# A change to a kernel

A Trainium2 kernel in raw Bass. Each change is traced through the code before it is run; then its result is given, and at the end why.

## The inputs

From the reference program:

~~~python
kernel_name = 'mk_decoder_postln_d1_seqx_r8_d43e91'
~~~

The reference program's inputs, by name, type and shape:

~~~text
x: float32 [8, 128, 256]
ctx_2048: float32 [8, 128, 256]
L0_attn_W: float32 [512, 256]
L0_attn_b: float32 [512]
L0_xattn_time_decay: float32 [256]
L0_xattn_time_first: float32 [256]
L0_ffn_W_up: float32 [1024, 256]
L0_ffn_b_up: float32 [1024]
L0_ffn_W_down: float32 [128, 1024]
L0_ffn_b_down: float32 [128]
L0_ffn_W_q: float32 [1024, 128]
L0_ffn_keys: float32 [8, 45, 2, 64]
L0_ffn_down_embed: float32 [2048, 128]
L0_ffn_up_embed: float32 [2048, 256]
~~~

## The kernel

This version passes the check below. Parts that the changes do not touch are left out, as marked.

~~~python
from contextlib import ExitStack
import concourse.bass as bass
from concourse import mybir
F32 = mybir.dt.float32
BF16 = mybir.dt.bfloat16
I32 = mybir.dt.int32
U32 = mybir.dt.uint32
ALU = mybir.AluOpType
ACT = mybir.ActivationFunctionType
AX_X = mybir.AxisListType.X
P = 128
def seq(which, *names):
    out = []
    for n in names:
        out.append((which, n) if isinstance(n, str) else (which, *n))
    return out
def rng(name, a, b):
    return [(name, i) for i in range(a, b)]
def gat(a, b):
    o = []
    for i in range(a, b):
        o += [("gather", i)]
        if i:
            o += [("gather_sum", i - 1)]
    if b == 8:
        o += [("gather_sum", 7)]
    return o
def spr(n):
    return [("rowT", n)] * (n >= 2) + [("wcols", n), ("spread", 2 * n), ("spread", 2 * n + 1)]
MIX_CHAIN = seq("m", "load", "attn", ("mean", 0), ("var", 0), "wkv1", "wkv2", "wkv3", ("mean", 1), ("var", 1),
          *rng("up", 0, 4), "down", "query", ("sim", 0), ("sim", 1), ("best", 0), ("best", 1))
MIX = MIX_CHAIN + seq("m", *rng("z", 0, 8), "choose", "rows")
EXP = seq("e", "slots", "keep", *rng("zrest", 0, 4), "col", ("rowT", 0), *rng("row", 0, 4), ("rowT", 1), *gat(0, 8), "weigh",
          *spr(0), *spr(1), *spr(2), *spr(3), ("outp", 0), ("outp", 1), ("out_stats", 0), ("out_stats", 1), ("out_norm", 0), ("out_norm", 1), "store")
BODY = (seq("m", "load", "attn") + seq("e", "slots", "keep", ("zrest", 0), ("zrest", 1), "col")
        + seq("m", ("mean", 0)) + seq("e", ("zrest", 2), ("zrest", 3), ("rowT", 0)) + seq("m", ("var", 0))
        + seq("e", ("rowT", 1)) + seq("m", "wkv1") + seq("e", *rng("row", 0, 4), *gat(0, 2)) + seq("m", "wkv2")
        + seq("e", *gat(2, 4)) + seq("m", "wkv3")+ seq("e", *gat(4, 6)) + seq("m", ("mean", 1)) + seq("e", *gat(6, 8))
        + seq("m", ("var", 1)) + seq("e", "weigh", ("wcols", 0), ("wcols", 1)) + seq("m", *rng("up", 0, 4))
# ... lines 40 to 42 left out
def decoder_kernel(nc, xT_in, ctxT_in, attn_WT, attn_b, time_decay, time_first, W_upT, b_up, W_downT, b_down,
                   W_qT, keys_T, down_embed_T, up_embed, out, a_scratch):
    D, TOK = xT_in.shape
    T = out.shape[1]
    KC = D // P
    PAR = 2
    GT = PAR * T
    GROUPS = TOK // GT
    SEQ = KC * PAR
    CROSS = W_upT.shape[1]
    CC = CROSS // P
    QC = W_qT.shape[1] // P
    HH, DK, PH, NK = keys_T.shape
    HEADS = QC
    HALVES = 2
    K8 = 8
    SLOTS = HEADS * K8
    NB = 16
    NROW = P
    BANKP = 16
    NBANK = T // BANKP
    NQ = 4
    QP = T // NQ
    EPS = 1e-5
    NEG = -1e38
    half_rows = (slice(0, SLOTS), slice(SLOTS, 2 * SLOTS))
    assert 2 * SLOTS == P and PAR * NB * BANKP == 512 and D == 256
    with ExitStack() as ctx:
        def sb(name, shape, dt):
            return ctx.enter_context(nc.sbuf_tensor(name, shape, dt))
        def sem(name):
            return ctx.enter_context(nc.semaphore(name))
        wa = sb("wa", [P, KC, 2 * D], F32)
        ba = sb("ba", [P, 2 * KC], F32)
        ba_half = sb("ba_half", [P, 2 * KC], F32)
        decay = sb("decay", [P, KC], F32)
        first = sb("first", [P, KC], F32)
        w_neg = sb("w_neg", [P, KC], F32)
        wup = sb("wup", [P, KC, CROSS], F32)
        bup = sb("bup", [P, CC], F32)
        bup_half = sb("bup_half", [P, CC], F32)
        wdn = sb("wdn", [P, CC, P], F32)
        bdn = sb("bdn", [P, 1], F32)
        wq = sb("wq", [P, QC * P], F32)
        keys = sb("keys", [P, PH, HH * NK], F32)
        deT = sb("deT", [P, NROW, NB], F32)
        ue = sb("ue", [P, NB, D], F32)
        ident = sb("ident", [P, P], F32)
        mean_w = sb("mean_w", [P, P], F32)
        row_id = sb("row_id", [P, 1], F32)
        iota_a = sb("iota_a", [P, NROW // 2, QP], BF16)
        iota8 = sb("iota8", [P, K8], F32)
        minus_half = sb("minus_half", [P, 1], F32)
        eps = sb("eps", [P, 1], F32)
        half = sb("half", [P, 1], F32)
        start_pat = sb("start_pat", [P, SEQ, T], F32)
        decay_pat = sb("decay_pat", [P, SEQ, T], F32)
        warm = sb("warm", [P, 1], F32)
        xT = sb("xT", [P, KC, GT], F32)
        vT = sb("vT", [P, KC, GT], F32)
        gates = sb("gates", [P, SEQ, T], F32)
# ... lines 104 to 106 left out
        W = KC * GT
        aa = sb("aa", [P, W + 1], F32)
# ... lines 109 to 113 left out
        eb = scr[:, 0:2 * W]
        ea = scr[:, 2 * W:4 * W]
        uk = scr[:, 4 * W:5 * W]
        q = scr[:, 5 * W:6 * W]
        kv = scr[:, 6 * W:7 * W]
        num = scr[:, 7 * W:8 * W]
# ... lines 120 to 122 left out
        bb = sb("bb", [P, W + 1], F32)
# ... lines 124 to 127 left out
        NS = PAR * SLOTS
# ... lines 129 to 149 left out
        Z = sb("Z", [P, NB, GT], F32)
        Zr = sb("Zr", [P, NB, GT], F32)
        A = Zr[:, :, :].rearrange("p b (r t) -> p r b t", r=PAR)
# ... lines 153 to 157 left out
        wcol = sb("wcol", [P, 2, 3, PAR * NB, QP], BF16)
# ... lines 159 to 165 left out
        Z_hi = Z[:, :, :].bitcast(BF16).rearrange("p b (t e) -> p b t e", e=2)
        Zr_hi = Zr[:, :, :].bitcast(BF16).rearrange("p b (t e) -> p b t e", e=2)
        bank = [ctx.enter_context(nc.psum_tensor(f"bank{i}", [P, 512], F32)) for i in range(8)]
        ps_pair = (bank[1], bank[2])
        ps_out = (bank[0], bank[1])
        ps_ring = (bank[3], bank[4], bank[6], bank[7])
        ps_ln = bank[5]
        s_x = sem("x_loaded")
        s_ctx = sem("ctx_loaded")
        s_w = [sem(f"weights_loaded{i}") for i in range(6)]
        s_const = sem("constants_ready")
        s_cst_pool = sem("pool_constants")
        s_neg = sem("decay_exp")
        s_params = sem("params_ready")
        s_gv = sem("gates_values_ready")
        s_setup = sem("decay_rate_ready")
# ... lines 182 to 185 left out
        s_cen = sem("centred_ready")
        s_sq = sem("squares_ready")
        s_var = sem("variance_ready")
        s_ve = sem("variance_eps_ready")
        s_rstd = sem("rstd_ready")
        s_ln = sem("ln_ready")
        s_pmax = sem("running_max_ready")
# ... lines 193 to 196 left out
        s_eb = sem("update_factors_ready")
        s_eax = sem("output_exponents_ready")
        s_ea = sem("output_factors_ready")
        s_up = sem("up_ready")
        s_act_h = sem("tanh_h_ready")
        s_h1 = sem("h1_ready")
        s_down = sem("down_ready")
# ... lines 204 to 218 left out
        s_zst = sem("z_stored")
        s_zr = sem("z_rest_ready")
# ... lines 221 to 230 left out
        s_out = sem("out_ready")
# ... lines 232 to 234 left out
        s_store = sem("out_stored")
        BASE, DMA_BASE = 1, 16
        primed = (s_keep, s_y, s_slotT, s_abpT, s_zst, s_g, s_a, s_ast, s_out, s_ob)
        def emit(eng, pieces, restart=None):
            def run(order, mix, exp):
                for which, name, *arg in order:
                    if name in pieces:
                        pieces[name](mix if which == "m" else exp, *arg)
                if restart:
                    restart()
            run(MIX, 0, None)
            with eng.Fori(0, GROUPS - 1) as g:
                run(BODY, g + 1, g)
            run(EXP, None, GROUPS - 1)
        block = ctx.enter_context(nc.Block())
        @block.sync
        def _(sp):
            sp.dma_start(wa[:, :, :], attn_WT.rearrange("(k p) d -> p k d", p=P)).then_inc(s_w[0], 16)
            sp.dma_start(ba[:, :], attn_b).then_inc(s_w[0], 16)
            sp.dma_start(decay[:, :], time_decay).then_inc(s_w[1], 16)
            sp.dma_start(first[:, :], time_first).then_inc(s_w[1], 16)
            sp.dma_start(bup[:, :], b_up).then_inc(s_w[1], 16)
            sp.dma_start(wup[:, :, :], W_upT.rearrange("(k p) d -> p k d", p=P)).then_inc(s_w[2], 16)
            sp.dma_start(wdn[:, :, :], W_downT.rearrange("(k p) d -> p k d", p=P)).then_inc(s_w[3], 16)
            sp.dma_start(bdn[:, :], b_down).then_inc(s_w[3], 16)
            sp.dma_start(wq[:, :], W_qT).then_inc(s_w[4], 16)
            sp.wait_ge(s_cst_pool, 2)
            for hh in range(HH):
                sp.dma_start(keys[hh * DK:(hh + 1) * DK, :, hh * NK:(hh + 1) * NK], keys_T[hh]).then_inc(s_w[4], 16)
            sp.dma_start(deT[:, :, :].rearrange("p a b -> p (a b)"), down_embed_T).then_inc(s_w[5], 16)
            sp.dma_start(ue[:, :, :].rearrange("p b d -> p (b d)"),
                         up_embed.rearrange("(a b) d -> a (b d)", b=NB)).then_inc(s_w[5], 16)
            def rows(g):
                sp.wait_ge(s_abp, g + 1)
                sp.dma_start(a_scratch[bass.ds(g, 1), :, :].rearrange("o t s -> t (o s)"), a16[:, :]).then_inc(s_scr, 16)
                sp.wait_ge(s_g, g * NBANK + BASE)
                sp.wait_ge(s_scr, g * 16 + 16)
                sp.dma_start(oh_row[:, :, :].rearrange("p t s -> p (t s)"),
                             a_scratch[bass.ds(g, 1), :, :].rearrange("o t s -> o (t s)").broadcast_to([P, T * P])
                             ).then_inc(s_ib, 16)
            def store(g):
                sp.wait_ge(s_ob, g * PAR + PAR + BASE)
                sp.dma_start(out.rearrange("(g r) t d -> g t r d", r=PAR)[bass.ds(g, 1)].rearrange("o t r d -> (o t) r d"),
                             ob[:, :, :]).then_inc(s_store, 16)
            emit(sp, dict(rows=rows, store=store))
            sp.wait_ge(s_store, 16 * GROUPS + DMA_BASE)
        @block.gpsimd
        def _(pool):
            for s in primed:
                pool.sem_inc(s, BASE)
            pool.sem_inc(s_store, DMA_BASE)
            nc.gpsimd.memset(keys[:, :, :], 0.0).then_inc(s_cst_pool, 1)
            nc.gpsimd.memset(ident[:, :], 0.0).then_inc(s_cst_pool, 1)
            nc.gpsimd.memset(minus_half[:, :], -0.5)
            nc.gpsimd.memset(eps[:, :], EPS)
            nc.gpsimd.memset(half[:, :], 0.5)
            nc.gpsimd.memset(mean_w[:, :], 1.0 / D)
            nc.gpsimd.memset(wcol[:, :, :, :, :], 0.0)
            nc.gpsimd.memset(pmax[:, 0:1], 0.0)
            nc.gpsimd.memset(aa[:, 0:1], 0.0)
            nc.gpsimd.memset(bb[:, 0:1], 0.0)
            nc.gpsimd.memset(gates[:, :, 0:1], 0.0)
            nc.gpsimd.memset(start_pat[:, :, :], 0.0).then_inc(s_cst_pool, 1)
            pool.wait_ge(s_cst_pool, 3)
            nc.gpsimd.memset(start_pat[:, :, 0:1], NEG)
            nc.gpsimd.iota(row_id[:, :], [[0, 1]], base=0, channel_multiplier=1, allow_small_or_imprecise_dtypes=True)
            nc.gpsimd.iota(iota8[:, :], [[1, K8]], base=0, channel_multiplier=0, allow_small_or_imprecise_dtypes=True)
            nc.gpsimd.iota(iota_a[:, :, :], [[1, NROW // 2], [0, QP]], base=0, channel_multiplier=0,
                           allow_small_or_imprecise_dtypes=True)
            nc.gpsimd.affine_select(out=ident[:, :], in_=ident[:, :], compare_op=ALU.not_equal, fill=1.0,
                                    base=0, pattern=[[-1, P]], channel_multiplier=1).then_inc(s_const, 1)
            def load(g):
                pool.wait_ge(s_y, g * 2 + BASE)
                cols = bass.ds(g * GT, GT)
                pool.dma_start(xT[:, :, :], xT_in.rearrange("(k p) t -> p k t", p=P)[:, :, cols]).then_inc(s_x, 16)
                pool.dma_start(vT[:, :, :], ctxT_in.rearrange("(k p) t -> p k t", p=P)[:, :, cols]).then_inc(s_ctx, 16)
            def wkv1(g):
                pool.wait_ge(s_pmax, g + 1)
                nc.gpsimd.tensor_tensor(pt[:, :], pmax[:, 0:W], start_pat[:, :, :].rearrange("p s t -> p (s t)"),
                                        ALU.add).then_inc(s_pt, 1)
            def zrest(g, n):
                c = slice(n * NB // NQ, (n + 1) * NB // NQ)
                pool.wait_ge(s_zr, g * NQ + n + 1)
                nc.gpsimd.tensor_tensor(Z_hi[:, c, :, 0], Zr[:, c, :], Zr_hi[:, c, :, 1],
                                        ALU.subtract).then_inc(s_zl, 1)
            emit(pool, dict(load=load, wkv1=wkv1, zrest=zrest))
        @block.scalar
        def _(act):
            act.wait_ge(s_w[1], 48)
            act.wait_ge(s_w[0], 32)
            nc.scalar.activation(w_neg[:, :], decay[:, :], ACT.Exp)
            nc.scalar.mul(ba_half[:, :], ba[:, :], 0.5)
            nc.scalar.mul(bup_half[:, :], bup[:, :], 0.5).then_inc(s_neg, 1)
            act.wait_ge(s_neg, 1)
            act.wait_ge(s_const, 1)
            act.wait_ge(s_w[3], 32)
            def attn(g):
                act.wait_ge(s_params, g * 2 + 1)
                for k in range(KC):
                    last = nc.scalar.activation(tanh_gv[:, k * GT:(k + 1) * GT], ps_ring[0][:, k * GT:(k + 1) * GT], ACT.Tanh,
                                                bias=ba_half[:, k:k + 1], scale=0.5)
                last.then_inc(s_tanh, 1)
                act.wait_ge(s_params, g * 2 + 2)
                for k in range(KC):
                    last = nc.scalar.activation(tanh_gv[:, W + k * GT:W + (k + 1) * GT],
                                                ps_ring[1][:, k * GT:(k + 1) * GT], ACT.Tanh,
                                                bias=ba[:, KC + k:KC + k + 1])
                act.wait_ge(s_tanh, g + 1)
                nc.scalar.activation(gates[:, :, 1:T], tanh_gv[:, 0:W].rearrange("p (s t) -> p s t", t=T)[:, :, 1:T],
                                     ACT.Identity, bias=half[:, 0:1], scale=0.5).then_inc(s_gv, 1)
            def mean(g, n):
                act.wait_ge(s_cen, g * 2 + n + 1)
                nc.scalar.activation(sq[:, :, :], (x1, x2)[n][:, :, :], ACT.Square).then_inc(s_sq, 1)
            def var(g, n):
                act.wait_ge(s_var, g * 2 + n + 1)
                nc.scalar.activation(rstd[:, :], ps_ln[:, GT:2 * GT], ACT.Sqrt, bias=eps[:, 0:1]).then_inc(s_rstd, 1)
            def wkv1(g):
                act.wait_ge(s_ln, g * 2 + 1)
                for c in range(KC):
                    last = nc.scalar.activation(uk[:, c * GT:(c + 1) * GT], x1[:, c, :], ACT.Identity,
                                                bias=first[:, c:c + 1])
                last.then_inc(s_uk, 1)
                act.wait_ge(s_ebx, g + 1)
                nc.scalar.activation(eb, eb, ACT.Exp).then_inc(s_eb, 1)
                act.wait_ge(s_eax, g + 1)
                nc.scalar.activation(ea, ea, ACT.Exp).then_inc(s_ea, 1)
            def keep(g):
                act.wait_ge(s_ln, g * 2 + 2)
                act.wait_ge(s_out, g * PAR + BASE)
                nc.scalar.copy(x2keep[:, :, :], x2[:, :, :]).then_inc(s_keep, 1)
            def up(g, j):
                act.wait_ge(s_up, g * (CC // 2) + j + 1)
                for c in (2 * j, 2 * j + 1):
                    ps = ps_ring[j][:, (c % 2) * GT:(c % 2 + 1) * GT]
                    nc.scalar.activation(hz[:, c, :], ps, ACT.Identity, bias=bup_half[:, c:c + 1], scale=0.5)
                    last = nc.scalar.activation(h1[:, c, :], ps, ACT.Tanh, bias=bup_half[:, c:c + 1], scale=0.5)
                last.then_inc(s_act_h, 1)
            def down(g):
                act.wait_ge(s_down, g + 1)
                nc.scalar.activation(hT[:, :], ps_ln[:, 0:GT], ACT.Identity, bias=bdn[:, 0:1]).then_inc(s_h, 1)
            def query(g):
                for j in range(QC // 2):
                    act.wait_ge(s_q, g * (QC // 2) + j + 1)
                    nc.scalar.copy(qT[:, 2 * j:2 * j + 2, :].rearrange("p c t -> p (c t)"),
                                   ps_ring[j][:, :]).then_inc(s_qT, 1)
            def z(g, n):
                act.wait_ge(s_z, g * NBANK + n + 1)
                if n == 0:
                    act.wait_ge(s_g, g * NBANK + BASE)
                nc.scalar.copy(Z[:, 2 * n:2 * n + 2, :].rearrange("p b t -> p (b t)"),
                               ps_ring[n % 4][:, :]).then_inc(s_zst, 1)
            def choose(g):
                act.wait_ge(s_top, g + 1)
                nc.scalar.activation(esc[:, :, :], esc[:, :, :], ACT.Exp).then_inc(s_esc, 1)
            def slots(g):
                act.wait_ge(s_abpT, g + 1 + BASE)
                nc.scalar.copy(aT[:, :], ps_ln[:, 0:T])
                nc.scalar.copy(bT[:, :], ps_ln[:, T:2 * T])
                nc.scalar.copy(pT[:, :], ps_ln[:, 2 * T:3 * T]).then_inc(s_slotT, 1)
            def weigh(g):
                act.wait_ge(s_m, g + 1)
                nc.scalar.activation(tw[:, :], zs[:, :], ACT.Tanh).then_inc(s_tw, 1)
            def spread(g, n):
                act.wait_ge(s_a, g * NBANK + n + 1 + BASE)
                nc.scalar.copy(A[:, :, :, n * BANKP:(n + 1) * BANKP].rearrange("p r b t -> p t r b"),
                               ps_pair[n % 2][:, :].rearrange("p (t r b) -> p t r b", t=BANKP, r=PAR)
                               ).then_inc(s_ast, 1)
            def out_stats(g, r):
                if r == PAR - 1:
                    act.wait_ge(s_vo, g * PAR + PAR)
                    nc.scalar.activation(vo[:, :], mv[:, :, 1], ACT.Sqrt, bias=eps[:, 0:1]).then_inc(s_ro, 1)
# ... lines 406 to 408 left out
        def _(dve):
            carriers = [0]
            def carry_wait():
                nc.vector.memset(spare[:, carriers[0]:carriers[0] + 1], 0.0)
                carriers[0] += 1
            def stepper(step_sem, per_group):
                count = [0]
                def step(g, ins, before_plain=False):
                    count[0] += 1
                    ins.then_inc(step_sem, 1)
                    dve.wait_ge(step_sem, g * per_group + count[0])
                    if before_plain:
                        carry_wait()
                def restart():
                    assert count[0] in (0, per_group), count[0]
                    count[0] = 0
                return step, restart
            mix_step, mix_restart = stepper(s_mix_step, 26)
            exp_step, exp_restart = stepper(s_exp_step, 9)
            def flat2(t):
                return t[:, :, :].rearrange("p k t -> p (k t)")
            def mean(g, n):
                dve.wait_ge(s_mean, g * 2 + n + 1)
                nc.vector.tensor_tensor((x1, x2)[n][:, :, :], y[:, :, :],
                                        ps_ln[:, 0:GT].unsqueeze(1).broadcast_to([P, KC, GT]),
                                        ALU.subtract).then_inc(s_cen, 1)
            def var(g, n):
                d = (x1, x2)[n]
                dve.wait_ge(s_cen, g * 2 + n + 1)
                dve.wait_ge(s_rstd, g * 2 + n + 1)
                mix_step(g, nc.vector.reciprocal(rstd[:, :], rstd[:, :]))
                nc.vector.tensor_tensor(d[:, :, :], d[:, :, :], rstd[:, :].unsqueeze(1).broadcast_to([P, KC, GT]),
                                        ALU.mult).then_inc(s_ln, 1)
            def attn(g):
                dve.wait_ge(s_gv, g + 1)
                mix_step(g, nc.vector.tensor_tensor_scan(flat2(y), gates[:, :, :].rearrange("p s t -> p (s t)"),
                                                         tanh_gv[:, W:2 * W], 0.0, ALU.mult, ALU.add))
                nc.vector.tensor_tensor(y[:, :, :], y[:, :, :], xT[:, :, :], ALU.add).then_inc(s_y, 1)
            k = flat2(x1)
            def wkv1(g):
                dve.wait_ge(s_ln, g * 2 + 1)
                nc.vector.tensor_tensor_scan(pmax[:, 1:W + 1], decay_pat[:, :, :].rearrange("p s t -> p (s t)"),
                                             k, 0.0, ALU.add, ALU.max).then_inc(s_pmax, 1)
                dve.wait_ge(s_pmax, g + 1)
                nc.vector.tensor_tensor(eb[:, W:2 * W], k, pmax[:, 1:W + 1], ALU.subtract)
                dve.wait_ge(s_pt, g + 1)
                for c in range(KC):
                    last = nc.vector.scalar_tensor_tensor(
                        eb[:, c * GT:(c + 1) * GT], pt[:, c * GT:(c + 1) * GT], w_neg[:, c:c + 1],
                        pmax[:, 1 + c * GT:1 + (c + 1) * GT], ALU.add, ALU.subtract)
                last.then_inc(s_ebx, 1)
                dve.wait_ge(s_ebx, g + 1)
                dve.wait_ge(s_uk, g + 1)
                mix_step(g, nc.vector.tensor_tensor(q, pt[:, :], uk, ALU.max))
                nc.vector.tensor_tensor(ea[:, 0:W], pt[:, :], q, ALU.subtract)
                nc.vector.tensor_tensor(ea[:, W:2 * W], uk, q, ALU.subtract).then_inc(s_eax, 1)
            def wkv2(g):
                dve.wait_ge(s_eb, g + 1)
                dve.wait_ge(s_ctx, g * 16 + 16)
                mix_step(g, nc.vector.tensor_tensor(kv, eb[:, W:2 * W], flat2(vT), ALU.mult))
                dve.wait_ge(s_keep, g + BASE)
                nc.vector.tensor_tensor_scan(aa[:, 1:W + 1], eb[:, 0:W], kv, 0.0, ALU.mult, ALU.add)
                nc.vector.tensor_tensor_scan(bb[:, 1:W + 1], eb[:, 0:W], eb[:, W:2 * W], 0.0, ALU.mult, ALU.add)
            def wkv3(g):
                dve.wait_ge(s_ea, g + 1)
                mix_step(g, nc.vector.tensor_tensor(num, ea[:, W:2 * W], flat2(vT), ALU.mult))
                nc.vector.tensor_tensor(uk, ea[:, 0:W], aa[:, 0:W], ALU.mult)
                mix_step(g, nc.vector.tensor_tensor(den, ea[:, 0:W], bb[:, 0:W], ALU.mult))
                nc.vector.tensor_tensor(num, num, uk, ALU.add)
                mix_step(g, nc.vector.tensor_tensor(den, den, ea[:, W:2 * W], ALU.add))
                mix_step(g, nc.vector.reciprocal(den, den))
                mix_step(g, nc.vector.tensor_tensor(num, num, den, ALU.mult))
                nc.vector.tensor_tensor(flat2(y), num, k, ALU.add).then_inc(s_y, 1)
            def up(g, j):
                dve.wait_ge(s_act_h, g * (CC // 2) + j + 1)
                c = slice(2 * j, 2 * j + 2)
                nc.vector.scalar_tensor_tensor(h1[:, c, :], h1[:, c, :], 1.0, hz[:, c, :],
                                               ALU.add, ALU.mult).then_inc(s_h1, 1)
            def halves_best(g, r):
                dve.wait_ge(s_sim, g * PAR + r + 1)
# ... lines 489 to 500 left out
            def choose(g):
# ... lines 502 to 540 left out
                nc.vector.tensor_tensor(abp[:, 2, :].rearrange("p (s k) -> p s k", k=K8), esc[:, :, :],
                                        esum[:, :].unsqueeze(2).broadcast_to([P, PAR * HEADS, K8]),
                                        ALU.mult).then_inc(s_abp, 1)
            def rowT(g, n):
                dve.wait_ge(s_a, g * NBANK + max(n - 1, 0) * 2 + BASE)
                for hf, src in ((0, aT), (1, aT_hi)):
                    last = nc.vector.tensor_tensor(
                        oh_rowT[:, n % 2, hf * NROW // 2:(hf + 1) * NROW // 2, :],
                        src[:, n * QP:(n + 1) * QP].unsqueeze(1).broadcast_to([P, NROW // 2, QP]),
                        iota_a[:, :, :], ALU.is_equal)
                last.then_inc(s_ohrT, 1)
            def col(g):
                dve.wait_ge(s_slotT, g + 1 + BASE)
                dve.wait_ge(s_a, g * NBANK + BASE)
                nc.vector.tensor_scalar(aT_hi[:, :], aT[:, :], -float(NROW // 2), None, ALU.add)
                for n in range(NQ):
                    last = nc.vector.tensor_tensor(
                        oh_col[:, :, n * QP:(n + 1) * QP],
                        bT[:, n * QP:(n + 1) * QP].unsqueeze(1).broadcast_to([P, NB, QP]),
                        iota_a[:, 0:NB, :], ALU.is_equal)
                exp_step(g, last)
            def zrest(g, n):
                if n == 0:
                    dve.wait_ge(s_out, g * PAR + BASE)
                c = slice(n * NB // NQ, (n + 1) * NB // NQ)
                dve.wait_ge(s_zst, g * NBANK + 2 * n + 2 + BASE)
                nc.vector.tensor_tensor(Zr[:, c, :], Z[:, c, :], Z_hi[:, c, :, 1], ALU.subtract).then_inc(s_zr, 1)
            def row(g, n):
                dve.wait_ge(s_ib, g * 16 + 16)
                o = oh_row[:, n * QP:(n + 1) * QP, :]
                nc.vector.tensor_scalar(o, o, row_id[:, 0:1], None, ALU.is_equal).then_inc(s_ohr, 1)
            def gather(g, n):
                dve.wait_ge(s_g, g * NBANK + n + 1 + BASE)
                if n >= 2:
                    dve.wait_ge(s_gsum, g * NBANK + n - 1)
                ps = ps_pair[n % 2][:, :].rearrange("p (t r b) -> p t r b", t=BANKP, r=PAR)
                for r, rows in enumerate(half_rows):
                    last = nc.vector.tensor_tensor(
                        zsel[rows, n % 2, :, :], ps[rows, :, r, :],
                        oh_col[rows, :, n * BANKP:(n + 1) * BANKP].rearrange("p b t -> p t b"), ALU.mult)
                last.then_inc(s_gused, 1)
            def gather_sum(g, n):
                dve.wait_ge(s_gused, g * NBANK + n + 1)
                nc.vector.tensor_reduce(zs[:, n * BANKP:(n + 1) * BANKP], zsel[:, n % 2, :, :], AX_X,
                                        ALU.add).then_inc(s_gsum, 1)
            def weigh(g):
                dve.wait_ge(s_gsum, g * NBANK + NBANK)
                nc.vector.scalar_tensor_tensor(zs[:, :], zs[:, :], 0.5, pT[:, :], ALU.mult, ALU.mult).then_inc(s_m, 1)
                dve.wait_ge(s_tw, g + 1)
                exp_step(g, nc.vector.scalar_tensor_tensor(wr[:, 0, :], tw[:, :], 1.0, zs[:, :], ALU.add, ALU.mult))
                exp_step(g, nc.vector.tensor_copy(w3[:, 0, :], wr[:, 0, :]))
                exp_step(g, nc.vector.tensor_tensor(wr[:, 1, :], wr[:, 0, :], w3[:, 0, :], ALU.subtract))
                exp_step(g, nc.vector.tensor_copy(w3[:, 1, :], wr[:, 1, :]))
                exp_step(g, nc.vector.tensor_tensor(w3[:, 2, :], wr[:, 1, :], w3[:, 1, :], ALU.subtract))
# ... lines 595 to 603 left out
            def out_stats(g, r):
                dve.wait_ge(s_out, g * PAR + r + 1 + BASE)
                exp_step(g, nc.vector.bn_stats(stats[:, r, :], ps_out[r][:, 0:D]), True)
                nc.vector.bn_aggr(mv[:, r, :], stats[:, r, :]).then_inc(s_vo, 1)
            def out_norm(g, r):
                if r == 0:
                    dve.wait_ge(s_ro, g + 1)
                    exp_step(g, nc.vector.reciprocal(vo[:, :], vo[:, :]))
                dve.wait_ge(s_store, g * 16 + DMA_BASE)
                nc.vector.tensor_scalar(ob[:, r, :], ps_out[r][:, 0:D], mv[:, r, 0:1], vo[:, r:r + 1],
                                        ALU.subtract, ALU.mult).then_inc(s_ob, 1)
            dve.wait_ge(s_const, 1)
            dve.wait_ge(s_neg, 1)
            nc.vector.tensor_scalar(w_neg[:, :], w_neg[:, :], -1.0, None, ALU.mult).then_inc(s_setup, 1)
            dve.wait_ge(s_setup, 1)
            for c in range(KC):
                sl = slice(c * PAR, (c + 1) * PAR)
                nc.vector.tensor_scalar(decay_pat[:, sl, :], start_pat[:, sl, :], w_neg[:, c:c + 1], None, ALU.add)
            def restart():
                mix_restart()
                exp_restart()
            emit(dve, dict(attn=attn, mean=mean, var=var, wkv1=wkv1, wkv2=wkv2, wkv3=wkv3, up=up, best=halves_best,
                           choose=choose, rowT=rowT, col=col, zrest=zrest, row=row, gather=gather,
                           gather_sum=gather_sum, weigh=weigh, wcols=wcols, out_stats=out_stats, out_norm=out_norm), restart)
        @block.tensor
        def _(pe):
            def mm(out_, lhsT, rhs, start, stop):
                return nc.tensor.matmul(out_, lhsT, rhs, start=start, stop=stop)
            pe.wait_ge(s_const, 1)
            pe.wait_ge(s_w[0], 32)
            pe.wait_ge(s_w[2], 16)
            pe.wait_ge(s_w[3], 32)
            pe.wait_ge(s_w[4], 48)
            pe.wait_ge(s_w[5], 32)
            def attn(g):
                pe.wait_ge(s_x, g * 16 + 16)
                pe.wait_ge(s_zst, g * NBANK + BASE)
                for d in range(2 * KC):
                    for k in range(KC):
                        last = mm(ps_ring[d // KC][:, (d % KC) * GT:(d % KC + 1) * GT],
                                  wa[:, k, d * P:(d + 1) * P], xT[:, k, :], k == 0, k == KC - 1)
                    if d % KC == KC - 1:
                        last.then_inc(s_params, 1)
            def mean(g, n):
                pe.wait_ge(s_slotT, g + BASE)
                pe.wait_ge(s_y, g * 2 + n + 1 + BASE)
                for k in range(KC):
                    last = mm(ps_ln[:, 0:GT], mean_w[:, :], y[:, k, :], k == 0, k == KC - 1)
                last.then_inc(s_mean, 1)
            def var(g, n):
                pe.wait_ge(s_sq, g * 2 + n + 1)
                for k in range(KC):
                    last = mm(ps_ln[:, GT:2 * GT], mean_w[:, :], sq[:, k, :], k == 0, k == KC - 1)
                last.then_inc(s_var, 1)
            def up(g, j):
                pe.wait_ge(s_ln, g * 2 + 2)
                for c in (2 * j, 2 * j + 1):
                    for k in range(KC):
                        last = mm(ps_ring[j][:, (c % 2) * GT:(c % 2 + 1) * GT],
                                  wup[:, k, c * P:(c + 1) * P], x2[:, k, :], k == 0, k == KC - 1)
                last.then_inc(s_up, 1)
            def down(g):
                for c in range(CC):
                    if c % 2 == 0:
                        pe.wait_ge(s_h1, g * (CC // 2) + c // 2 + 1)
                    last = mm(ps_ln[:, 0:GT], wdn[:, c, :], h1[:, c, :], c == 0, c == CC - 1)
                last.then_inc(s_down, 1)
            def query(g):
                pe.wait_ge(s_h, g + 1)
                for c in range(QC):
                    last = mm(ps_ring[c // 2][:, (c % 2) * GT:(c % 2 + 1) * GT],
                              wq[:, c * P:(c + 1) * P], hT[:, :], True, True)
                    if c % 2:
                        last.then_inc(s_q, 1)
            def sim(g, r):
                pe.wait_ge(s_qT, g * (QC // 2) + QC // 2)
                for c in range(QC):
                    hf, hp = c // (QC // 2), c % (QC // 2)
                    last = mm(ps_ring[2 * r + hf][:, hp * HH * NK:(hp + 1) * HH * NK],
                              qT[:, c, r * T:(r + 1) * T], keys[:, c, :], True, True)
                last.then_inc(s_sim, 1)
            def z(g, n):
                if n == 0:
                    pe.wait_ge(s_simused, g * PAR + PAR)
                if n >= 4:
                    pe.wait_ge(s_zst, g * NBANK + n - 3 + BASE)
                for j in range(2):
                    last = mm(ps_ring[n % 4][:, j * GT:(j + 1) * GT], deT[:, :, 2 * n + j], hT[:, :], True, True)
                last.then_inc(s_z, 1)
            def slots(g):
                pe.wait_ge(s_abp, g + 1)
                for i in range(3):
                    last = nc.tensor.transpose(ps_ln[:, i * T:(i + 1) * T], abp[:, i, :], ident[:, :])
                last.then_inc(s_abpT, 1)
            def gather(g, n):
                if n == 0:
                    pe.wait_ge(s_zl, g * NQ + NQ)
                    pe.wait_ge(s_ast, g * NBANK + BASE)
                    pe.wait_ge(s_ob, g * PAR + BASE)
# ... lines 703 to 741 left out
def kernel(x, ctx_2048, L0_attn_W, L0_attn_b, L0_xattn_time_decay, L0_xattn_time_first, L0_ffn_W_up, L0_ffn_b_up,
# ... lines 743 to 746 left out
    def lay(a):
        return np.ascontiguousarray(a)
    def cols(a):
        a = np.asarray(a)
        return lay(a.reshape(-1, P).T)
    x, ctx_2048 = np.asarray(x), np.asarray(ctx_2048)
    B, T, D = x.shape
# ... lines 754 to 772 left out
    args = [nc.dram_tensor(name, a.shape, mybir.dt.from_np(a.dtype), kind="ExternalInput").ap()
            for name, a in arrays.items()]
    out = nc.dram_tensor("out", (B, T, D), F32, kind="ExternalOutput").ap()
    a_scratch = nc.dram_tensor("a_scratch", (B // 2, T, P), BF16, kind="Internal").ap()
# ... lines 777 to 779 left out
~~~

## The check

Each version is built for the chip and then run in the instruction-level simulator with its race detector on. The run must end, and the outputs must be finite and agree with the reference within bounds. A version can fail by a data race, a semaphore race, a deadlock, NaN or inf, wrong values, a read of memory that it has not written, or a refusal by the build. The simulator fills memory that was never written with NaN and refuses most reads of bytes that still belong to an earlier tile.

## Change 1, to the kernel above

~~~diff
--- before.py
+++ after.py
@@ -32,8 +32,8 @@
 MIX = MIX_CHAIN + seq("m", *rng("z", 0, 8), "choose", "rows")
 EXP = seq("e", "slots", "keep", *rng("zrest", 0, 4), "col", ("rowT", 0), *rng("row", 0, 4), ("rowT", 1), *gat(0, 8), "weigh",
           *spr(0), *spr(1), *spr(2), *spr(3), ("outp", 0), ("outp", 1), ("out_stats", 0), ("out_stats", 1), ("out_norm", 0), ("out_norm", 1), "store")
-BODY = (seq("m", "load", "attn") + seq("e", "slots", "keep", ("zrest", 0), ("zrest", 1), "col")
-        + seq("m", ("mean", 0)) + seq("e", ("zrest", 2), ("zrest", 3), ("rowT", 0)) + seq("m", ("var", 0))
+BODY = (seq("m", "load") + seq("e", *rng("zrest", 0, 4)) + seq("m", "attn") + seq("e", "slots", "keep", "col")
+        + seq("m", ("mean", 0)) + seq("e", ("rowT", 0)) + seq("m", ("var", 0))
         + seq("e", ("rowT", 1)) + seq("m", "wkv1") + seq("e", *rng("row", 0, 4), *gat(0, 2)) + seq("m", "wkv2")
         + seq("e", *gat(2, 4)) + seq("m", "wkv3")+ seq("e", *gat(4, 6)) + seq("m", ("mean", 1)) + seq("e", *gat(6, 8))
         + seq("m", ("var", 1)) + seq("e", "weigh", ("wcols", 0), ("wcols", 1)) + seq("m", *rng("up", 0, 4))
@@ -92,12 +92,10 @@
         row_id = sb("row_id", [P, 1], F32)
         iota_a = sb("iota_a", [P, NROW // 2, QP], BF16)
         iota8 = sb("iota8", [P, K8], F32)
-        minus_half = sb("minus_half", [P, 1], F32)
         eps = sb("eps", [P, 1], F32)
         half = sb("half", [P, 1], F32)
         start_pat = sb("start_pat", [P, SEQ, T], F32)
         decay_pat = sb("decay_pat", [P, SEQ, T], F32)
-        warm = sb("warm", [P, 1], F32)
         xT = sb("xT", [P, KC, GT], F32)
         vT = sb("vT", [P, KC, GT], F32)
         gates = sb("gates", [P, SEQ, T], F32)
@@ -170,11 +168,21 @@
         ps_out = (bank[0], bank[1])
         ps_ring = (bank[3], bank[4], bank[6], bank[7])
         ps_ln = bank[5]
+        s_x_first = sem("x_of_first_group_loaded")
+        s_ctx_first = sem("ctx_of_first_group_loaded")
         s_x = sem("x_loaded")
         s_ctx = sem("ctx_loaded")
-        s_w = [sem(f"weights_loaded{i}") for i in range(6)]
-        s_const = sem("constants_ready")
-        s_cst_pool = sem("pool_constants")
+        s_bias = sem("biases_loaded")
+        s_w_attn = sem("attention_weights_loaded")
+        s_w_up = sem("up_weights_loaded")
+        s_w_down = sem("down_weights_loaded")
+        s_w_query = sem("query_weights_loaded")
+        s_w_down_embed = sem("down_embed_loaded")
+        s_w_up_embed = sem("up_embed_loaded")
+        s_const = sem("small_constants_ready")
+        s_pat = sem("start_pattern_step")
+        s_zeros = sem("zeros_ready")
+        s_tables = sem("tables_ready")
         s_neg = sem("decay_exp")
         s_params = sem("params_ready")
         s_gv = sem("gates_values_ready")
@@ -186,7 +194,6 @@
         s_cen = sem("centred_ready")
         s_sq = sem("squares_ready")
         s_var = sem("variance_ready")
-        s_ve = sem("variance_eps_ready")
         s_rstd = sem("rstd_ready")
         s_ln = sem("ln_ready")
         s_pmax = sem("running_max_ready")
@@ -197,6 +204,8 @@
         s_eb = sem("update_factors_ready")
         s_eax = sem("output_exponents_ready")
         s_ea = sem("output_factors_ready")
+        s_aa = sem("value_sums_ready")
+        s_num = sem("numerator_step")
         s_up = sem("up_ready")
         s_act_h = sem("tanh_h_ready")
         s_h1 = sem("h1_ready")
@@ -235,6 +244,8 @@
         s_store = sem("out_stored")
         BASE, DMA_BASE = 1, 16
         primed = (s_keep, s_y, s_slotT, s_abpT, s_zst, s_g, s_a, s_ast, s_out, s_ob)
+        def first_group(g):
+            return isinstance(g, int) and g == 0
         def emit(eng, pieces, restart=None):
             def run(order, mix, exp):
                 for which, name, *arg in order:
@@ -246,24 +257,25 @@
             with eng.Fori(0, GROUPS - 1) as g:
                 run(BODY, g + 1, g)
             run(EXP, None, GROUPS - 1)
+        def load_inputs(eng, g, s_x, s_ctx):
+            cols = bass.ds(g * GT, GT)
+            eng.dma_start(xT[:, :, :], xT_in.rearrange("(k p) t -> p k t", p=P)[:, :, cols]).then_inc(s_x, 16)
+            eng.dma_start(vT[:, :, :], ctxT_in.rearrange("(k p) t -> p k t", p=P)[:, :, cols]).then_inc(s_ctx, 16)
         block = ctx.enter_context(nc.Block())
         @block.sync
         def _(sp):
-            sp.dma_start(wa[:, :, :], attn_WT.rearrange("(k p) d -> p k d", p=P)).then_inc(s_w[0], 16)
-            sp.dma_start(ba[:, :], attn_b).then_inc(s_w[0], 16)
-            sp.dma_start(decay[:, :], time_decay).then_inc(s_w[1], 16)
-            sp.dma_start(first[:, :], time_first).then_inc(s_w[1], 16)
-            sp.dma_start(bup[:, :], b_up).then_inc(s_w[1], 16)
-            sp.dma_start(wup[:, :, :], W_upT.rearrange("(k p) d -> p k d", p=P)).then_inc(s_w[2], 16)
-            sp.dma_start(wdn[:, :, :], W_downT.rearrange("(k p) d -> p k d", p=P)).then_inc(s_w[3], 16)
-            sp.dma_start(bdn[:, :], b_down).then_inc(s_w[3], 16)
-            sp.dma_start(wq[:, :], W_qT).then_inc(s_w[4], 16)
-            sp.wait_ge(s_cst_pool, 2)
+            load_inputs(sp, 0, s_x_first, s_ctx_first)
+            sp.dma_start(wa[:, :, :], attn_WT.rearrange("(k p) d -> p k d", p=P)).then_inc(s_w_attn, 16)
+            sp.dma_start(wup[:, :, :], W_upT.rearrange("(k p) d -> p k d", p=P)).then_inc(s_w_up, 16)
+            sp.dma_start(wdn[:, :, :], W_downT.rearrange("(k p) d -> p k d", p=P)).then_inc(s_w_down, 16)
+            sp.dma_start(bdn[:, :], b_down).then_inc(s_w_down, 16)
+            sp.dma_start(wq[:, :], W_qT).then_inc(s_w_query, 16)
+            sp.wait_ge(s_zeros, 1)
             for hh in range(HH):
-                sp.dma_start(keys[hh * DK:(hh + 1) * DK, :, hh * NK:(hh + 1) * NK], keys_T[hh]).then_inc(s_w[4], 16)
-            sp.dma_start(deT[:, :, :].rearrange("p a b -> p (a b)"), down_embed_T).then_inc(s_w[5], 16)
+                sp.dma_start(keys[hh * DK:(hh + 1) * DK, :, hh * NK:(hh + 1) * NK], keys_T[hh]).then_inc(s_w_query, 16)
+            sp.dma_start(deT[:, :, :].rearrange("p a b -> p (a b)"), down_embed_T).then_inc(s_w_down_embed, 16)
             sp.dma_start(ue[:, :, :].rearrange("p b d -> p (b d)"),
-                         up_embed.rearrange("(a b) d -> a (b d)", b=NB)).then_inc(s_w[5], 16)
+                         up_embed.rearrange("(a b) d -> a (b d)", b=NB)).then_inc(s_w_up_embed, 16)
             def rows(g):
                 sp.wait_ge(s_abp, g + 1)
                 sp.dma_start(a_scratch[bass.ds(g, 1), :, :].rearrange("o t s -> t (o s)"), a16[:, :]).then_inc(s_scr, 16)
@@ -283,51 +295,64 @@
             for s in primed:
                 pool.sem_inc(s, BASE)
             pool.sem_inc(s_store, DMA_BASE)
-            nc.gpsimd.memset(keys[:, :, :], 0.0).then_inc(s_cst_pool, 1)
-            nc.gpsimd.memset(ident[:, :], 0.0).then_inc(s_cst_pool, 1)
-            nc.gpsimd.memset(minus_half[:, :], -0.5)
+            nc.gpsimd.memset(half[:, :], 0.5)
             nc.gpsimd.memset(eps[:, :], EPS)
-            nc.gpsimd.memset(half[:, :], 0.5)
-            nc.gpsimd.memset(mean_w[:, :], 1.0 / D)
-            nc.gpsimd.memset(wcol[:, :, :, :, :], 0.0)
+            nc.gpsimd.memset(gates[:, :, 0:1], 0.0)
+            nc.gpsimd.memset(mean_w[:, :], 1.0 / D).then_inc(s_const, 1)
+            nc.gpsimd.memset(start_pat[:, :, :], 0.0).then_inc(s_pat, 1)
+            nc.gpsimd.memset(keys[:, :, :], 0.0).then_inc(s_zeros, 1)
+            pool.wait_ge(s_pat, 1)
             nc.gpsimd.memset(pmax[:, 0:1], 0.0)
             nc.gpsimd.memset(aa[:, 0:1], 0.0)
             nc.gpsimd.memset(bb[:, 0:1], 0.0)
-            nc.gpsimd.memset(gates[:, :, 0:1], 0.0)
-            nc.gpsimd.memset(start_pat[:, :, :], 0.0).then_inc(s_cst_pool, 1)
-            pool.wait_ge(s_cst_pool, 3)
-            nc.gpsimd.memset(start_pat[:, :, 0:1], NEG)
+            nc.gpsimd.memset(start_pat[:, :, 0:1], NEG).then_inc(s_pat, 1)
+            nc.gpsimd.memset(ident[:, :], 0.0).then_inc(s_zeros, 1)
             nc.gpsimd.iota(row_id[:, :], [[0, 1]], base=0, channel_multiplier=1, allow_small_or_imprecise_dtypes=True)
             nc.gpsimd.iota(iota8[:, :], [[1, K8]], base=0, channel_multiplier=0, allow_small_or_imprecise_dtypes=True)
             nc.gpsimd.iota(iota_a[:, :, :], [[1, NROW // 2], [0, QP]], base=0, channel_multiplier=0,
                            allow_small_or_imprecise_dtypes=True)
+            pool.wait_ge(s_zeros, 2)
             nc.gpsimd.affine_select(out=ident[:, :], in_=ident[:, :], compare_op=ALU.not_equal, fill=1.0,
-                                    base=0, pattern=[[-1, P]], channel_multiplier=1).then_inc(s_const, 1)
+                                    base=0, pattern=[[-1, P]], channel_multiplier=1).then_inc(s_tables, 1)
+            nc.gpsimd.memset(wcol[:, :, :, :, :], 0.0).then_inc(s_tables, 1)
             def load(g):
+                if first_group(g):
+                    return
                 pool.wait_ge(s_y, g * 2 + BASE)
-                cols = bass.ds(g * GT, GT)
-                pool.dma_start(xT[:, :, :], xT_in.rearrange("(k p) t -> p k t", p=P)[:, :, cols]).then_inc(s_x, 16)
-                pool.dma_start(vT[:, :, :], ctxT_in.rearrange("(k p) t -> p k t", p=P)[:, :, cols]).then_inc(s_ctx, 16)
+                load_inputs(pool, g, s_x, s_ctx)
             def wkv1(g):
                 pool.wait_ge(s_pmax, g + 1)
                 nc.gpsimd.tensor_tensor(pt[:, :], pmax[:, 0:W], start_pat[:, :, :].rearrange("p s t -> p (s t)"),
                                         ALU.add).then_inc(s_pt, 1)
+            def wkv3(g):
+                pool.wait_ge(s_ea, g + 1)
+                nc.gpsimd.tensor_tensor(num, ea[:, W:2 * W], vT[:, :, :].rearrange("p k t -> p (k t)"), ALU.mult)
+                pool.wait_ge(s_aa, g + 1)
+                nc.gpsimd.tensor_tensor(uk, ea[:, 0:W], aa[:, 0:W], ALU.mult).then_inc(s_num, 1)
+                pool.wait_ge(s_num, g * 2 + 1)
+                nc.gpsimd.tensor_tensor(num, num, uk, ALU.add).then_inc(s_num, 1)
             def zrest(g, n):
+                if n == 0:
+                    pool.wait_ge(s_out, g * PAR + BASE)
                 c = slice(n * NB // NQ, (n + 1) * NB // NQ)
+                pool.wait_ge(s_zst, g * NBANK + 2 * n + 2 + BASE)
+                nc.gpsimd.tensor_tensor(Zr[:, c, :], Z[:, c, :], Z_hi[:, c, :, 1], ALU.subtract).then_inc(s_zr, 1)
                 pool.wait_ge(s_zr, g * NQ + n + 1)
                 nc.gpsimd.tensor_tensor(Z_hi[:, c, :, 0], Zr[:, c, :], Zr_hi[:, c, :, 1],
                                         ALU.subtract).then_inc(s_zl, 1)
-            emit(pool, dict(load=load, wkv1=wkv1, zrest=zrest))
+            emit(pool, dict(load=load, wkv1=wkv1, wkv3=wkv3, zrest=zrest))
         @block.scalar
         def _(act):
-            act.wait_ge(s_w[1], 48)
-            act.wait_ge(s_w[0], 32)
+            act.dma_start(ba[:, :], attn_b).then_inc(s_bias, 16)
+            act.dma_start(decay[:, :], time_decay).then_inc(s_bias, 16)
+            act.dma_start(first[:, :], time_first).then_inc(s_bias, 16)
+            act.dma_start(bup[:, :], b_up).then_inc(s_bias, 16)
+            act.wait_ge(s_bias, 64)
             nc.scalar.activation(w_neg[:, :], decay[:, :], ACT.Exp)
             nc.scalar.mul(ba_half[:, :], ba[:, :], 0.5)
             nc.scalar.mul(bup_half[:, :], bup[:, :], 0.5).then_inc(s_neg, 1)
             act.wait_ge(s_neg, 1)
             act.wait_ge(s_const, 1)
-            act.wait_ge(s_w[3], 32)
             def attn(g):
                 act.wait_ge(s_params, g * 2 + 1)
                 for k in range(KC):
@@ -370,6 +395,8 @@
                     last = nc.scalar.activation(h1[:, c, :], ps, ACT.Tanh, bias=bup_half[:, c:c + 1], scale=0.5)
                 last.then_inc(s_act_h, 1)
             def down(g):
+                if first_group(g):
+                    act.wait_ge(s_w_down, 32)
                 act.wait_ge(s_down, g + 1)
                 nc.scalar.activation(hT[:, :], ps_ln[:, 0:GT], ACT.Identity, bias=bdn[:, 0:1]).then_inc(s_h, 1)
             def query(g):
@@ -439,7 +466,19 @@
                 mix_step(g, nc.vector.reciprocal(rstd[:, :], rstd[:, :]))
                 nc.vector.tensor_tensor(d[:, :, :], d[:, :, :], rstd[:, :].unsqueeze(1).broadcast_to([P, KC, GT]),
                                         ALU.mult).then_inc(s_ln, 1)
+            def patterns():
+                dve.wait_ge(s_neg, 1)
+                nc.vector.tensor_scalar(w_neg[:, :], w_neg[:, :], -1.0, None, ALU.mult).then_inc(s_setup, 1)
+                dve.wait_ge(s_setup, 1)
+                dve.wait_ge(s_pat, 2)
+                for c in range(KC):
+                    sl = slice(c * PAR, (c + 1) * PAR)
+                    last = nc.vector.tensor_scalar(decay_pat[:, sl, :], start_pat[:, sl, :], w_neg[:, c:c + 1], None, ALU.add)
+                last.then_inc(s_setup, 1)
+                dve.wait_ge(s_setup, 2)
             def attn(g):
+                if first_group(g):
+                    patterns()
                 dve.wait_ge(s_gv, g + 1)
                 mix_step(g, nc.vector.tensor_tensor_scan(flat2(y), gates[:, :, :].rearrange("p s t -> p (s t)"),
                                                          tanh_gv[:, W:2 * W], 0.0, ALU.mult, ALU.add))
@@ -464,19 +503,21 @@
                 nc.vector.tensor_tensor(ea[:, W:2 * W], uk, q, ALU.subtract).then_inc(s_eax, 1)
             def wkv2(g):
                 dve.wait_ge(s_eb, g + 1)
-                dve.wait_ge(s_ctx, g * 16 + 16)
+                if first_group(g):
+                    dve.wait_ge(s_ctx_first, 16)
+                else:
+                    dve.wait_ge(s_ctx, g * 16)
                 mix_step(g, nc.vector.tensor_tensor(kv, eb[:, W:2 * W], flat2(vT), ALU.mult))
                 dve.wait_ge(s_keep, g + BASE)
-                nc.vector.tensor_tensor_scan(aa[:, 1:W + 1], eb[:, 0:W], kv, 0.0, ALU.mult, ALU.add)
-                nc.vector.tensor_tensor_scan(bb[:, 1:W + 1], eb[:, 0:W], eb[:, W:2 * W], 0.0, ALU.mult, ALU.add)
+                nc.vector.tensor_tensor_scan(aa[:, 1:W + 1], eb[:, 0:W], kv, 0.0, ALU.mult, ALU.add).then_inc(s_aa, 1)
+                mix_step(g, nc.vector.tensor_tensor_scan(bb[:, 1:W + 1], eb[:, 0:W], eb[:, W:2 * W], 0.0,
+                                                         ALU.mult, ALU.add))
             def wkv3(g):
                 dve.wait_ge(s_ea, g + 1)
-                mix_step(g, nc.vector.tensor_tensor(num, ea[:, W:2 * W], flat2(vT), ALU.mult))
-                nc.vector.tensor_tensor(uk, ea[:, 0:W], aa[:, 0:W], ALU.mult)
                 mix_step(g, nc.vector.tensor_tensor(den, ea[:, 0:W], bb[:, 0:W], ALU.mult))
-                nc.vector.tensor_tensor(num, num, uk, ALU.add)
                 mix_step(g, nc.vector.tensor_tensor(den, den, ea[:, W:2 * W], ALU.add))
                 mix_step(g, nc.vector.reciprocal(den, den))
+                dve.wait_ge(s_num, g * 2 + 2)
                 mix_step(g, nc.vector.tensor_tensor(num, num, den, ALU.mult))
                 nc.vector.tensor_tensor(flat2(y), num, k, ALU.add).then_inc(s_y, 1)
             def up(g, j):
@@ -550,6 +591,7 @@
                         iota_a[:, :, :], ALU.is_equal)
                 last.then_inc(s_ohrT, 1)
             def col(g):
+                dve.wait_ge(s_tables, 2)
                 dve.wait_ge(s_slotT, g + 1 + BASE)
                 dve.wait_ge(s_a, g * NBANK + BASE)
                 nc.vector.tensor_scalar(aT_hi[:, :], aT[:, :], -float(NROW // 2), None, ALU.add)
@@ -559,12 +601,6 @@
                         bT[:, n * QP:(n + 1) * QP].unsqueeze(1).broadcast_to([P, NB, QP]),
                         iota_a[:, 0:NB, :], ALU.is_equal)
                 exp_step(g, last)
-            def zrest(g, n):
-                if n == 0:
-                    dve.wait_ge(s_out, g * PAR + BASE)
-                c = slice(n * NB // NQ, (n + 1) * NB // NQ)
-                dve.wait_ge(s_zst, g * NBANK + 2 * n + 2 + BASE)
-                nc.vector.tensor_tensor(Zr[:, c, :], Z[:, c, :], Z_hi[:, c, :, 1], ALU.subtract).then_inc(s_zr, 1)
             def row(g, n):
                 dve.wait_ge(s_ib, g * 16 + 16)
                 o = oh_row[:, n * QP:(n + 1) * QP, :]
@@ -612,31 +648,22 @@
                 dve.wait_ge(s_store, g * 16 + DMA_BASE)
                 nc.vector.tensor_scalar(ob[:, r, :], ps_out[r][:, 0:D], mv[:, r, 0:1], vo[:, r:r + 1],
                                         ALU.subtract, ALU.mult).then_inc(s_ob, 1)
-            dve.wait_ge(s_const, 1)
-            dve.wait_ge(s_neg, 1)
-            nc.vector.tensor_scalar(w_neg[:, :], w_neg[:, :], -1.0, None, ALU.mult).then_inc(s_setup, 1)
-            dve.wait_ge(s_setup, 1)
-            for c in range(KC):
-                sl = slice(c * PAR, (c + 1) * PAR)
-                nc.vector.tensor_scalar(decay_pat[:, sl, :], start_pat[:, sl, :], w_neg[:, c:c + 1], None, ALU.add)
             def restart():
                 mix_restart()
                 exp_restart()
             emit(dve, dict(attn=attn, mean=mean, var=var, wkv1=wkv1, wkv2=wkv2, wkv3=wkv3, up=up, best=halves_best,
-                           choose=choose, rowT=rowT, col=col, zrest=zrest, row=row, gather=gather,
+                           choose=choose, rowT=rowT, col=col, row=row, gather=gather,
                            gather_sum=gather_sum, weigh=weigh, wcols=wcols, out_stats=out_stats, out_norm=out_norm), restart)
         @block.tensor
         def _(pe):
             def mm(out_, lhsT, rhs, start, stop):
                 return nc.tensor.matmul(out_, lhsT, rhs, start=start, stop=stop)
-            pe.wait_ge(s_const, 1)
-            pe.wait_ge(s_w[0], 32)
-            pe.wait_ge(s_w[2], 16)
-            pe.wait_ge(s_w[3], 32)
-            pe.wait_ge(s_w[4], 48)
-            pe.wait_ge(s_w[5], 32)
             def attn(g):
-                pe.wait_ge(s_x, g * 16 + 16)
+                if first_group(g):
+                    pe.wait_ge(s_w_attn, 16)
+                    pe.wait_ge(s_x_first, 16)
+                else:
+                    pe.wait_ge(s_x, g * 16)
                 pe.wait_ge(s_zst, g * NBANK + BASE)
                 for d in range(2 * KC):
                     for k in range(KC):
@@ -645,6 +672,8 @@
                     if d % KC == KC - 1:
                         last.then_inc(s_params, 1)
             def mean(g, n):
+                if first_group(g):
+                    pe.wait_ge(s_const, 1)
                 pe.wait_ge(s_slotT, g + BASE)
                 pe.wait_ge(s_y, g * 2 + n + 1 + BASE)
                 for k in range(KC):
@@ -656,6 +685,8 @@
                     last = mm(ps_ln[:, GT:2 * GT], mean_w[:, :], sq[:, k, :], k == 0, k == KC - 1)
                 last.then_inc(s_var, 1)
             def up(g, j):
+                if first_group(g):
+                    pe.wait_ge(s_w_up, 16)
                 pe.wait_ge(s_ln, g * 2 + 2)
                 for c in (2 * j, 2 * j + 1):
                     for k in range(KC):
@@ -663,12 +694,16 @@
                                   wup[:, k, c * P:(c + 1) * P], x2[:, k, :], k == 0, k == KC - 1)
                 last.then_inc(s_up, 1)
             def down(g):
+                if first_group(g):
+                    pe.wait_ge(s_w_down, 32)
                 for c in range(CC):
                     if c % 2 == 0:
                         pe.wait_ge(s_h1, g * (CC // 2) + c // 2 + 1)
                     last = mm(ps_ln[:, 0:GT], wdn[:, c, :], h1[:, c, :], c == 0, c == CC - 1)
                 last.then_inc(s_down, 1)
             def query(g):
+                if first_group(g):
+                    pe.wait_ge(s_w_query, 48)
                 pe.wait_ge(s_h, g + 1)
                 for c in range(QC):
                     last = mm(ps_ring[c // 2][:, (c % 2) * GT:(c % 2 + 1) * GT],
@@ -683,6 +718,10 @@
                               qT[:, c, r * T:(r + 1) * T], keys[:, c, :], True, True)
                 last.then_inc(s_sim, 1)
             def z(g, n):
+                if first_group(g):
+                    pe.wait_ge(s_w_down_embed, 16)
+                    pe.wait_ge(s_w_up_embed, 16)
+                    pe.wait_ge(s_tables, 1)
                 if n == 0:
                     pe.wait_ge(s_simused, g * PAR + PAR)
                 if n >= 4:
~~~

### Trace

1. The diff in order, without judgement.
- BODY: all four `zrest` pieces move before mix `attn`. `slots`, `keep`, `col` follow it.
- Buffers: `minus_half` and `warm` go.
- Semaphores: `s_w[i]` is split by weight. `s_cst_pool` becomes `s_pat`, `s_zeros`, `s_tables`. `s_x_first`, `s_ctx_first`, `s_bias`, `s_aa`, `s_num` are new, and `s_ve` goes.
- `first_group` and `load_inputs` are added. SP loads `xT`, `vT` of group 0.
- Pool: constants are reordered, `load(0)` returns early, a new `wkv3` writes `num` and `uk`, and `zrest` gains the `Zr` subtraction.
- ACT: issues four bias DMAs on `s_bias`; the `s_w_down` wait moves to `down`.
- DVE: `patterns()` moves into `attn(0)`, `wkv2` and `wkv3` lose or gain steps, `col` waits on `s_tables`, `zrest` is removed.
- PE: the waits at the top move into `attn`, `mean`, `up`, `down`, `query`, `z` of the first group.

2. BODY and `zrest`. Could Pool block for ever? In the first loop trip mix=1 and exp=0. `load(1)` waits `s_y >= 3`: primed 1, plus the two increments of `attn(0)` and `wkv3(0)`. `zrest(0, n)` waits `s_out >= 1` (primed) and `s_zst >= 2n+3`; `z(0, 0..7)` leaves `s_zst` at 9, so n=3 (value 9) is met. For a middle g the terms are `g*2+1` and `g*8+9` at most, both produced by earlier work. Pool has no stall here that depends on its own later work.

3. `zrest` bytes. Pool writes `Zr`, increments `s_zr` by 1 and waits `s_zr >= g*4+n+1` before reading `Zr_hi`. PE `gather` waits `s_zl >= g*4+4`, and Pool's increment of `s_zl` follows both subtractions. `A` aliases `Zr`; the wait `s_out >= g*PAR+BASE` that DVE had at n=0 goes along to Pool. The operands are all SBUF, legal for Pool. Closed for the printed part; `outp` and `spread` on PE are left out.

4. Does the split of group 0 from the rest count correctly? `load_inputs(pool, 1, ...)` brings `s_x` and `s_ctx` to 16, and PE waits `s_x >= 1*16`. At the last group GROUPS-1 the count is 16*(GROUPS-1), equal to `g*16`. In group 0 PE waits `s_x_first >= 16`. `g + 1` from the loop is not an int, and the final EXP run passes mix None, so `first_group` is true only in the prologue.

5. Pool constants. `keys` gives `s_zeros` 1 and `ident` 2, on one Pool queue; SP waits 1 for `keys`. The full `start_pat` memset gives `s_pat` 1, Pool waits it, the NEG memset gives 2, and DVE `patterns` waits 2. `ident` is cleared before `pool.wait_ge(s_zeros, 2)` and the `affine_select`. PE waits `s_tables >= 1` in `z(0, n)`, before `slots(0)` reads `ident`.

6. Readers of the small tables after the DVE wait on `s_const` is gone. Is `iota8` ready for `choose(0)`, which runs before any `col`? The body of `choose` is left out. DVE `wkv1(0)` waits `s_pt >= 1`, and that increment rides a Pool instruction issued after both `iota8` and the completed `s_zeros >= 2` wait. The Trainium skill, "GPSIMD Engine Reference", says consecutive Pool instructions do not synchronise different cores, but each core takes its instructions in turn, and completion needs all eight cores; so the later completion covers the earlier iota. `row_id`, `iota_a` and `wcol` are covered for DVE by `s_tables >= 2` in `col`. `aa[:, 0:1]` and `pmax[:, 0:1]` precede the `ident` memset that Pool waits on; `bb[:, 0:1]` is covered for DVE by `s_pt`.

7. ACT and gates. `s_const` rides `mean_w`, issued after `half`, `eps`, `gates[:, :, 0:1]`. ACT waits it, and DVE `attn` waits `s_gv` from ACT. `ba`, `decay`, `first`, `bup` need `s_bias >= 64`, the sum of four DMAs. `bdn` is read in `down(0)` after `s_w_down >= 32`. No gap.

8. Step counts. `mix_step` must total 26. Before, `wkv2` had 1 and `wkv3` 5; now `wkv2` has 2 (`kv`, `bb`) and `wkv3` 4 (`den`, `den`, reciprocal, final `num`). The sum stays 6. `zrest` never called `exp_step`, so 9 stays.

9. Pool `wkv3`, the scratch side. `uk` and `ea` are read by DVE before `s_eax`, and ACT's `s_ea` follows `s_eax`, so Pool writing `uk` after `s_ea >= g+1` is ordered. `aa` is ready by `s_aa >= g+1`. `s_num` goes 2g to 2g+1 (after the `uk` product), Pool waits that, then the add gives 2g+2, and DVE waits `g*2+2`. DVE's final read of `num` in group g precedes its `wkv1(g+1)`, which `s_ea` covers. Some other views of `scr` are left out.

10. Pool `wkv3`, the `vT` side. The first instruction is `nc.gpsimd.tensor_tensor(num, ea[:, W:2 * W], vT[...], ALU.mult)`. Who orders it behind the load of `vT`? The only wait before it is `pool.wait_ge(s_ea, g + 1)`. `s_ea` comes from ACT after `s_eax` (and `s_ebx`), which DVE raises at the end of `wkv1`. The context waits, `s_ctx_first >= 16` and `s_ctx >= g*16`, stand in DVE `wkv2`, after `wkv1`. So the chain behind `s_ea` does not contain them. The wait `s_aa >= g+1`, which would carry that order (it follows the DVE context wait), comes only after the read of `vT`.

11. Could anything else order that DMA? In group 1 Pool issues the `xT` DMA on `s_x`, then the `vT` DMA on `s_ctx`. PE waits only `s_x >= 16`, the earlier DMA. Pool itself only issued the DMA; issuing is not landing. Pool's other waits between, in `zrest` and `wkv1`, lead to `s_out`, `s_zst`, `s_zr`, `s_pmax`, none behind `s_ctx`. In group 0 SP issues the `vT` DMA before `wa`; PE waits `s_w_attn`, but the Trainium skill, "DMA: Bandwidth & Descriptors", says that DMAs through the same engine or queue are not ordered and that the completion semaphore is the ordering available. So the write of `vT` and Pool's read are unordered in every group. In the passing version the DVE did this product after its own `s_ctx` wait; moving it to Pool lost that order.

12. The opposite direction: does `load(g+1)` overwrite `vT` too early? It waits `s_y` of `wkv3(g)`, which follows `s_num >= 2g+2`, hence Pool's `vT` read. Ordered.

13. Remaining PE waits: `wup` by `s_w_up >= 16`, `wdn` by 32, `wq` and `keys` by `s_w_query >= 48` (one plus HH=2 DMAs, as the former 48), `deT` and `ue` by 16 each. All stand before first use.

14. Weighing. No deadlock and no miscounted wait appeared. The missing order between the `vT` DMA and Pool's first product exists on every schedule as an absent edge. Timing would usually let the data land first, so values might come out right, but a race detector looks at the edge. The forecast is a data race on `vT`, met in the prologue group, or in group 1 if queue order were credited.

Verdict before the run: it fails with a data race (chance of passing: 10 in 100).

### Result

The version failed with a data race.

~~~text
RaceCondition: Single-core race (core 0)
READ(vT) without proper synchronization with prior op WRITE(vT) that updates ctx_loaded to 16, but this READ only waited on ctx_loaded >= 0. The prior op is SDMA packets on SWDGE queue 0 (qPoolDynamic) engines 0,1,2,3,4,5,6,7,8,9,10,11,12,13,14,15 (#1 on engine 0).
Prior Instruction I-168 :  PL DMACopy out=[dt.float32@vT_set:[[512, 128], [256, 2], [1, 256]], R64[Pool_bcreg0_lo:Pool_bcreg0_hi]] in=[dt.float32@ctxT_in_set:R[Pool_tmp_165][[1024, 128], [131072, 2], [1, 256]], R64[Pool_bcreg0_lo:Pool_bcreg0_hi]] queue=qPoolDynamic mode=Copy oob_is_err=True cce_op=AluOpType.bypass single_packet=False ant_dge_precooked=False  update:S[ctx_loaded]+=16
Current Instruction I-215 :  PL TensorTensor wait:S[output_factors_ready]>=R[Pool_tmp_210] out=[dt.float32@scr_set+3584:[[4096, 128], [1, 512]]] in=[dt.float32@scr_set+1536:[[4096, 128], [1, 512]], dt.float32@vT_set:[[512, 128], [1, 512]]] op=AluOpType.mult 
~~~

## Trying a fix

Steps 10 and 11 found this fault: I-215 is Pool's first product in `wkv3`, reading `vT`; I-168 is the load that raises `ctx_loaded` to 16, while the read's ordering reaches only 0. The `s_aa` wait must precede that product.

~~~diff
--- before.py
+++ after.py
@@ -327,6 +327,6 @@
             def wkv3(g):
                 pool.wait_ge(s_ea, g + 1)
+                pool.wait_ge(s_aa, g + 1)
                 nc.gpsimd.tensor_tensor(num, ea[:, W:2 * W], vT[:, :, :].rearrange("p k t -> p (k t)"), ALU.mult)
-                pool.wait_ge(s_aa, g + 1)
                 nc.gpsimd.tensor_tensor(uk, ea[:, 0:W], aa[:, 0:W], ALU.mult).then_inc(s_num, 1)
                 pool.wait_ge(s_num, g * 2 + 1)
~~~

DVE raises `s_aa` after its wait on `s_ctx_first` or `s_ctx`, so both Pool products now follow the landed `vT` in every group. No count changes. DVE needs nothing from this `wkv3` before raising `s_aa`, so no cycle arises. What remains is a second race that the first hid, likely only through left-out views of `scr` overlapping `num` or `uk`; that risk looks small. Chance of passing: 87 in 100.

The patched version passed the check.

The run confirms that this order clears the race and that no second fault shows in the simulator; the patched version was not run on a chip. The patch cures the fault but adds more order than needed: Pool's first product now also waits for DVE's `kv` product and `aa` scan, an overlap given up. Waiting in Pool `wkv3` on the context load's own semaphores would keep it, so the try's "must precede" is too strict: that is one way to get the order, not the only one. The forecast's remark on `scr` views was a guess at left-out lines.

## Why change 1 failed

The deciding rule is from the Trainium skill's "DMA: Bandwidth & Descriptors": the ordering that a kernel has is the completion semaphore, and its full increment says that the data has landed. Before the change, DVE's own `dve.wait_ge(s_ctx, g * 16 + 16)` in `wkv2` stood before the product. In change 1 the product waits only on `s_ea`, and from group 1 on nothing behind `s_ea` waits for that group's context load. A chip could therefore multiply by the previous group's context; the version was not run there.

The trace in hindsight. The forecast of a data race was right. Step 10 decided it, by finding `s_ea` raised without the context wait and `s_aa` taken too late.

Step 11 is false in "unordered in every group", and step 14 in "exists on every schedule" as far as group 0 goes, and in "met in the prologue group". In group 0 SP issues `vT` before `wa`, both over 128 partitions, hence 16 engines each. The DMA page says a semaphore increment lands after every earlier write of its engine, so `s_w_attn >= 16`, carried through PE to `s_ea`, covers `vT`. The missing order begins at group 1, where `vT` follows `xT`. The message agrees: its read waits on a register value, as in the loop, and its load raises `ctx_loaded` to 16, which is the load of group 1.

Step 9 also misstates one access: before `s_eax` DVE reads `uk` but writes `ea`, and it reads `ea` only in `wkv3`. The order it draws from `s_eax` and `s_ea` still holds.

The patched version's pass settles the checker's view of steps 3, 6 and 9, which rested partly on left-out `outp`, `spread`, `choose` and `scr` lines.

To carry over. When an instruction that reads a DMA's destination moves to another engine, or ahead of a wait, check that a wait for the full count of that DMA's completion semaphore stands before the read, or is carried by a semaphore already awaited there. A later DMA's full count serves too where, as in group 0, it is on the same queue and covers every engine that the first one used. Issuing the DMA from that same engine does not count.
